# A change to a kernel

A Trainium2 kernel in Tile. Each change is traced through the code before it is run; then its result is given, and at the end why.

## The kernel

This version passes the check below. Parts that the changes do not touch are left out, as marked.

~~~python
import math
from contextlib import ExitStack
import numpy as np
import concourse.bass as bass
import concourse.tile as tile
from concourse import mybir
from concourse.masks import make_identity
from concourse._compat import with_exitstack
F32 = mybir.dt.float32
I32 = mybir.dt.int32
AF = mybir.ActivationFunctionType
ALU = mybir.AluOpType
AX = mybir.AxisListType
PSUM = bass.MemoryType.PSUM
P = 128
D = 256
H = 16
HD = 16
PW = 32
NE = 64
TOPK = 6
CAP = 96
F = 128
SF = 512
LN_EPS = 1e-5
LAMBDA_INIT = 0.8 - 0.6 * math.exp(-0.3 * 0)
LOW = -1.0e30
LOWER = -3.0e38
XPW = D + NE
# ... lines 30 to 53 left out
):
    nc = tc.nc
    B, T, _ = x.shape
    S = cond.shape[1]
    NI = T // P
    NT = B * T
    assert T == 2 * P and S <= P
    const = ctx.enter_context(tc.tile_pool(name="const", bufs=1))
    dram = ctx.enter_context(tc.tile_pool(name="dram", bufs=1, space=bass.MemoryType.DRAM))
    xp = dram.tile([NT + CAP, XPW], F32, name="xp")
    acc = [dram.tile([NT + CAP, D], F32, name=f"acc{n}") for n in range(2)]
    x2T_d = dram.tile([D, NT], F32, name="x2T_d")
    ident = const.tile([P, P], F32, name="ident")
    make_identity(nc, ident)
    def weights(src, name, pool=const):
        k, m = src.shape
        t = pool.tile([P, k // P, m], F32, name=name)
        nc.sync.dma_start(out=t, in_=src.rearrange("(c p) m -> p c m", p=P))
        return t
    def row(src, name):
        n = src.shape[0]
        t = const.tile([P, n], F32, name=name)
        nc.scalar.dma_start(out=t, in_=src.unsqueeze(0).to_broadcast([P, n]))
        return t
    w_qkv = weights(qkv_w, "w_qkv")
    b_qk = row(qkv_b[: 2 * D], "b_qk")
    cosr = const.tile([P, NI, HD], F32, name="cosr")
    sinr = const.tile([P, NI, HD], F32, name="sinr")
# ... lines 82 to 93 left out
    bv = const.tile([P, 2, D // P], F32, name="bv")
    nc.scalar.dma_start(out=bv[:, 0, :], in_=qkv_b[2 * D :].rearrange("(c p) -> p c", p=P))
    nc.scalar.dma_start(out=bv[:, 1, :], in_=xin_b[2 * D :].rearrange("(c p) -> p c", p=P))
    mhalf = const.tile([P, 4], F32, name="mhalf")
    nc.gpsimd.memset(mhalf, -0.5)
    rank_i = const.tile([P, NT // P], I32, name="rank_i")
    nc.gpsimd.iota(rank_i, pattern=[[-P, NT // P]], base=NT, channel_multiplier=-1)
    rank = const.tile([P, NT // P], F32, name="rank")
    nc.vector.tensor_copy(rank, rank_i)
    slot_i = const.tile([P, 1], I32, name="slot_i")
    nc.gpsimd.iota(slot_i, pattern=[[0, 1]], base=0, channel_multiplier=1)
    slot_f = const.tile([P, 1], F32, name="slot_f")
    nc.vector.tensor_copy(slot_f, slot_i)
    zero = const.tile([P, XPW], F32, name="zero")
    nc.gpsimd.memset(zero, 0.0)
    nc.scalar.dma_start(out=xp[NT : NT + CAP, :], in_=zero[:CAP])
    for a in acc:
        nc.scalar.dma_start(out=a[NT : NT + CAP, :], in_=zero[:CAP, :D])
    lam_v = const.tile([P, 4, HD // 2], F32, name="lam_v")
    for n, v in enumerate(lams):
        nc.scalar.dma_start(out=lam_v[:, n, :], in_=v.unsqueeze(0).to_broadcast([P, HD // 2]))
    lam_p = const.tile([P, 2, HD // 2], F32, name="lam_p")
    lam_q = lam_v.rearrange("p (a b) d -> p a b d", b=2)
    nc.vector.tensor_mul(lam_p, lam_q[:, :, 0, :], lam_q[:, :, 1, :])
    lam_s = const.tile([P, 2], F32, name="lam_s")
    nc.vector.tensor_reduce(lam_s, lam_p, AX.X, ALU.add)
    lam_e = const.tile([P, 2], F32, name="lam_e")
    nc.scalar.activation(lam_e, lam_s, AF.Exp)
    lam = const.tile([P, 1], F32, name="lam")
    nc.vector.tensor_sub(lam, lam_e[:, 0:1], lam_e[:, 1:2])
    nc.vector.tensor_scalar(lam, lam, LAMBDA_INIT, 1.0 - LAMBDA_INIT, ALU.add, ALU.mult)
    coef = const.tile([P, 2, H], F32, name="coef")
    nc.vector.memset(coef[:, 0, :], 1.0 - LAMBDA_INIT)
    nc.vector.tensor_copy(coef[:, 1, :], lam.to_broadcast([P, H]))
    with (
        tc.tile_pool(name="bps", bufs=1, space=PSUM) as bps,
        tc.tile_pool(name="bsb", bufs=1) as bsb,
    ):
        for n, (w, b) in enumerate(((w_out, b_out), (w_xout, b_xout))):
            ps = bps.tile([P, D], F32, name=f"bps{n}")
            for c in range(D // P):
                nc.tensor.matmul(
                    ps,
                    lhsT=bv[:, n, c : c + 1].to_broadcast([P, P]),
# ... lines 138 to 141 left out
            if n == 0:
                nc.vector.tensor_add(b, ps, b)
            else:
                more = bsb.tile([P, D], F32, name="more")
                nc.vector.tensor_sub(lam, coef[:, 0, 0:1], coef[:, 1, 0:1])
                nc.vector.tensor_scalar(more, ps, lam, None, ALU.mult)
                nc.vector.tensor_add(b, more, b)
    class InOrder:
        def __init__(self, engine):
            self.engine, self.last = engine, None
        def __getattr__(self, name):
            f = getattr(self.engine, name)
            def call(*args, **kwargs):
                ins = f(*args, **kwargs)
                if self.last is not None:
                    tc.add_manual_dep(
                        ins.ins,
                        self.last.name,
                        mybir.DependencyInfo(
                            mybir.DependencyClass.NoSync, mybir.DependencyReason.DATA
                        ),
                        reason="program order",
                    )
                self.last = ins.ins
                return ins
            return call
    pe, dve, act, pool = (InOrder(e) for e in (nc.tensor, nc.vector, nc.scalar, nc.gpsimd))
    ffn = ctx.enter_context(tc.tile_pool(name="ffn", bufs=2))
    scp = ctx.enter_context(tc.tile_pool(name="scp", bufs=2, space=PSUM))
    trp = ctx.enter_context(tc.tile_pool(name="trp", bufs=4, space=PSUM))
    def bank():
        return trp.tile([P, 512], F32, tag="tr", name="tr")
    GROUP = 4
    NR = CAP // 8
    found = [const.tile([P, CAP + GROUP * P], F32, name=f"found{n}") for n in range(2)]
    nc.gpsimd.memset(found[0], 0.0)
    def best_round(step, dst, src):
        n, out = divmod(step, 2)
        if out == 0:
            dve.max(dst[:, 8 * n : 8 * n + 8], src)
        elif n < NR - 1:
            dve.match_replace(
                out=src,
                in_to_replace=dst[:, 8 * n : 8 * n + 8],
                in_values=src,
                imm_value=-1.0,
            )
    TB = min(512, NT)
    NQ = TB // P
    NBLK = NT // TB
    ys, whole = {}, set()
    def shared(ypool):
        def load(k):
            t = ffn.tile([P, D // P, TB], F32, tag="x2T", name="x2T")
            nc.sync.dma_start(
                out=t,
                in_=x2T_d[:, k * TB : (k + 1) * TB].rearrange("(c p) t -> p c t", p=P),
            )
            return t
        def gelu(hp, gT):
            act.activation(gT, hp[:, :, :TB], AF.Gelu_apprx_tanh)
        def keep(k, q2, ps):
            if q2 == 0:
                ys[k] = ypool().tile([P, NQ, D], F32, tag="y", name="y")
            act.copy(ys[k][:, 2 * q2 : 2 * q2 + 2, :], ps)
            if 2 * q2 + 2 == NQ:
                whole.add(k)
        before = None
        loaded = {0: load(0)}
        gTs = {}
        for k in range(NBLK + 1):
            for f2 in range(2):
                if k == NBLK:
                    continue
                if f2 == 1 and k + 1 < NBLK:
                    loaded[k + 1] = load(k + 1)
                if before:
                    before()
                hp = scp.tile([P, 2, 512], F32, tag="sc", name="h")
                for f in range(2):
                    f0 = (2 * f2 + f) * P
                    for c in range(D // P):
                        pe.matmul(
                            hp[:, f, :TB],
                            lhsT=w_s1[:, c, f0 : f0 + P],
                            rhs=loaded[k][:, c, :],
# ... lines 228 to 230 left out
                gT = gTs[k, f2] = ffn.tile([P, 2, TB], F32, tag="gT", name="gT", bufs=4)
                before = lambda hp=hp, gT=gT: gelu(hp, gT)
                yield
            for q2 in range(NQ // 2):
                if k == 0:
                    continue
# ... lines 237 to 239 left out
                for q in range(2):
                    for f in range(SF // P):
                        pe.matmul(
                            ps[:, q, :],
                            lhsT=gTs[k - 1, f // 2][
# ... lines 245 to 254 left out
    with ExitStack() as one:
        pads = one.enter_context(tc.tile_pool(name="pads", bufs=1))
        wk = one.enter_context(tc.tile_pool(name="wk", bufs=2))
        small = one.enter_context(tc.tile_pool(name="small", bufs=2))
        hs = HD // 2
        TICKS = 16
        def padded(shape, name, n, ones=()):
            out = []
            for i in range(n):
                t = pads.tile(shape, F32, name=f"{name}{i}")
                nc.gpsimd.memset(t, 0.0)
                for view in ones:
                    nc.vector.memset(view(t), 1.0)
                out.append(t)
            return out
# ... lines 270 to 278 left out
        for i in range(2):
            t = pads.tile([P, NI, NE + 8], F32, name=f"vals{i}")
# ... lines 281 to 283 left out
        def both(v):
            return v.unsqueeze(1).to_broadcast([P, NI, v.shape[1]])
        class Batch:
            def __init__(self, b):
                self.b = b
                self.qk, self.v, self.xq, self.xk, self.xv, self.vals = (
                    p[b % len(p)] for p in (pad_qk, pad_v, pad_xq, pad_xk, pad_xv, all_vals)
                )
                self.ps = {}
                self.t = {}
                self.m1, self.e1, self.m2, self.e2 = 0, 10, 40, 50
                for tick, part, f, *args in self.steps():
                    plan.setdefault((TICKS * b + tick, part), []).append((f, args))
            def steps(self):
                b = self.b
                out = [
# ... lines 300 to 392 left out
            def transpose(self, key, src):
                src = src()
                ps = self.ps[key] = bank().rearrange("p (c t) -> p c t", c=D // P)
                for i in range(NI):
                    for c in range(D // P):
                        pe.transpose(
                            ps[:, c, i * P : (i + 1) * P], src[:, i, c * P : (c + 1) * P], ident
                        )
            def moved(self, key):
                t = self.t[key] = wk.tile([P, D // P, T], F32, tag="T2", name="T2", bufs=3)
                act.copy(t, self.ps.pop(key))
            def heads(self, key, gg, pad):
                ps = self.ps[key, gg] = bank().rearrange("p (g t) -> p g t", g=2)
                for g in range(2):
                    for i in range(NI):
                        h0 = 4 * (2 * gg + g)
                        pe.transpose(
                            ps[:, g, i * P : (i + 1) * P],
                            pad(i)[:, h0 : h0 + 4, :].rearrange("p h w -> p (h w)"),
                            ident,
                        )
            def heads_moved(self, key, gg):
                tag = "kT" if key == "kT" else "qT"
                t = self.t[key, gg] = wk.tile(
                    [P, 2, T], F32, tag=tag, name=tag, bufs=4 if tag == "kT" else 8
                )
                act.copy(t, self.ps.pop((key, gg)))
            def project(self, key, to, w):
                srcT = self.t.pop(key)
                ps = self.ps[to] = bank().rearrange("p (i m) -> p i m", i=NI)
                for i in range(NI):
                    for c in range(D // P):
                        pe.matmul(
                            ps[:, i, :],
                            lhsT=srcT[:, c, i * P : (i + 1) * P],
                            rhs=w[:, c, :],
                            start=(c == 0),
                            stop=(c == D // P - 1),
                        )
            def stats(self, n):
                r = self.x1 if n == 1 else self.xpt
                st = small.tile([P, NI, 6], F32, tag="st", name="st")
                self.mv = small.tile([P, NI, 2], F32, tag="mv", name="mv")
                for i in range(NI):
                    dve.bn_stats(st[:, i, :], r[:, i, :D])
                    dve.bn_aggr(self.mv[:, i, :], st[:, i, :])
                rs = small.tile([P, NI], F32, tag="rs", name="rs")
                pool.tensor_scalar(rs, self.mv[:, :, 1], LN_EPS, None, ALU.add)
                self.rstd = small.tile([P, NI], F32, tag="rstd", name="rstd")
                pool.tensor_tensor(self.rstd, rs, mhalf[:, :NI], ALU.pow)
            def normalise(self, n):
                r = self.x1 if n == 1 else self.xpt
                for i in range(NI):
                    dve.tensor_scalar(
                        r[:, i, :D],
                        r[:, i, :D],
                        self.mv[:, i, 0:1],
                        self.rstd[:, i : i + 1],
                        ALU.subtract,
                        ALU.mult,
                    )
            def load(self):
                self.xt = wk.tile([P, NI, D], F32, tag="xt", name="xt", bufs=3)
                nc.sync.dma_start(out=self.xt, in_=x[self.b].rearrange("(i p) d -> p i d", p=P))
            def project_qk(self, i):
                ps = self.ps["qk", i] = bank()
                for c in range(D // P):
                    pe.matmul(
                        ps,
                        lhsT=self.t["xT"][:, c, i * P : (i + 1) * P],
                        rhs=w_qkv[:, c, : 2 * D],
                        start=(c == 0),
                        stop=(c == D // P - 1),
                    )
            def project_v(self):
                self.project("xT", "v", w_qkv[:, :, 2 * D :])
            def rotate(self, i):
                if i == 0:
                    pool.memset(self.qk[:, :, 0, :, c0], 0.0)
                qkb = wk.tile([P, 2 * H, HD], F32, tag="qkb", name="qkb")
                dve.tensor_add(
                    qkb.rearrange("p a d -> p (a d)"), self.ps.pop(("qk", i)), b_qk
                )
                rc = wk.tile([P, 2 * H, HD], F32, tag="rc", name="rc", bufs=1)
                pool.tensor_mul(rc, qkb, cosr[:, i : i + 1, :].to_broadcast([P, 2 * H, HD]))
                pool.tensor_mul(qkb, qkb, sinr[:, i : i + 1, :].to_broadcast([P, 2 * H, HD]))
                c2 = rc.rearrange("p a (d two) -> p a two d", two=2)
                s2 = qkb.rearrange("p a (d two) -> p a two d", two=2)
                pf = self.qk[:, i].rearrange("p a h w -> p (a h) w")
                pool.tensor_sub(pf[:, :, : HD // 2], c2[:, :, 0, :], s2[:, :, 1, :])
                pool.tensor_add(pf[:, :, HD // 2 : HD], c2[:, :, 1, :], s2[:, :, 0, :])
            def bias_x(self):
                pool.tensor_add(self.xt, self.xt, both(b_out))
            def put_v(self):
                act.copy(
                    self.v[:, :, :, :HD].rearrange("p i h d -> p (i h) d"),
                    self.ps.pop("v").rearrange("p i (h d) -> p (i h) d", h=H),
                )
            def cond_transpose(self):
                ct = wk.tile([S, D], F32, tag="ct", name="ct")
                nc.sync.dma_start(out=ct, in_=cond[self.b])
                ps = self.ps["c"] = bank().rearrange("p (c t) -> p c t", c=2)
                for c in range(D // P):
                    pe.transpose(ps[:, c, :S], ct[:, c * P : (c + 1) * P], ident[:S, :S])
            def cond_moved(self):
                t = self.t["c"] = wk.tile([P, D // P, S], F32, tag="cT", name="cT", bufs=1)
                act.copy(t, self.ps.pop("c")[:, :, :S])
            def cond_project(self):
                kv = self.ps["kv"] = bank()
                for c in range(D // P):
                    pe.matmul(
                        kv[:S, :],
                        lhsT=self.t["c"][:, c, :],
                        rhs=w_xin[:, c, D:],
                        start=(c == 0),
                        stop=(c == D // P - 1),
                    )
            def put_kv(self):
                kvh = self.ps.pop("kv")[:S, :].rearrange("p (a h d) -> p a h d", a=2, h=H)
                bk = b_xqk[:S, D:].rearrange("p (h d) -> p h d", h=H)
                for s in range(2):
                    cols = slice(s * hs, (s + 1) * hs)
                    dve.tensor_add(self.xk[:S, s, :, cols], kvh[:, 0, :, cols], bk[:, :, cols])
                act.copy(self.xv[:S, :, :HD], kvh[:, 1])
            def keys_transpose(self, gg):
                ps = self.ps["k2", gg] = bank().rearrange("p (g t) -> p g t", g=4)
                for g2 in range(2):
                    for s in range(2):
                        h0 = 4 * (2 * gg + g2)
                        pe.transpose(
                            ps[:, 2 * g2 + s, :S],
                            self.xk[:S, s, h0 : h0 + 4, :].rearrange("p h w -> p (h w)"),
                            ident[:S, :S],
                        )
            def keys_moved(self, gg):
                if gg == 0:
                    self.kT2 = wk.tile([P, 4, 2, S], F32, tag="kT2", name="kT2")
                act.copy(
                    self.kT2[:, 2 * gg : 2 * gg + 2].rearrange("p g s k -> p (g s) k"),
                    self.ps.pop(("k2", gg))[:, :, :S],
                )
            def maxima(self, k):
                cross = k >= self.m2
                g, j0 = divmod(2 * (k - (self.m2 if cross else self.m1)), 4)
                sc = scp.tile([P, 2, 512], F32, tag="sc", name="sc")
                qT = self.t["yT" if cross else "qT", g // 2]
                mms = []
                for i in range(NI):
                    for j in range(2):
                        rows = slice(PW * (j0 + j), PW * (j0 + j + 1))
                        if cross:
                            rhs = self.kT2[rows, g].rearrange("p s k -> p (s k)")
                        else:
                            rhs = self.t["kT", g // 2][rows, g % 2, :]
                        n = 2 * S if cross else T
                        mms.append(
                            (
                                sc[:, j, i * n : (i + 1) * n],
# ... lines 551 to 577 left out
            def weights(self, k):
# ... lines 579 to 581 left out
                sc = scp.tile([P, 2, 512], F32, tag="sc", name="sc")
# ... lines 583 to 593 left out
                def read():
                    pt = wk.tile([P, 2, 512], F32, tag="pt", name="pt", bufs=4)
                    scale = 1.0 / math.sqrt(hs) if cross else HD**-0.5
                    act.activation(pt[:n], sc[:n], AF.Exp, scale=scale)
                    self.t["pt", g, j0] = pt
                return mms, read
            def values(self, g):
                gg, g2 = divmod(g, 2)
                if g2 == 0:
                    self.ps["av"] = trp.tile([P, 2, T], F32, tag="tr", name="av")
# ... lines 604 to 613 left out
            def values_moved(self, gg):
                ot = self.t["ot", gg] = wk.tile([P, 2, T], F32, tag="ot", name="ot", bufs=6)
                act.copy(ot, self.ps.pop("av"))
            def back(self, i):
                ps = self.ps["b", i] = bank()
                for g in range(4):
                    pe.transpose(
                        ps[:, g * P : (g + 1) * P],
                        self.t["ot", g // 2][:, g % 2, i * P : (i + 1) * P],
                        ident,
                    )
            def weigh(self, i):
                if i == 0:
                    self.at = wk.tile([P, NI, D], F32, tag="at", name="at")
                pw = self.ps.pop(("b", i)).rearrange("p (h w) -> p h w", h=H)
                rd = small.tile([P, H], F32, tag="rd", name="rd")
                dve.reciprocal(rd, pw[:, :, HD])
                dve.tensor_mul(
                    self.at[:, i, :].rearrange("p (h d) -> p h d", h=H),
                    pw[:, :, :HD],
                    rd.unsqueeze(2).to_broadcast([P, H, HD]),
                )
            def residual_1(self):
                self.x1 = wk.tile([P, NI, D], F32, tag="x1", name="x1", bufs=3)
                dve.tensor_add(self.x1, self.ps.pop("o"), self.xt)
            def put_q(self):
                ps = self.ps.pop("q")
                pool.memset(self.xq[:, :, :, HD : HD + 2], 0.0)
                for i in range(NI):
                    dve.tensor_add(
                        self.xq[:, i, :, :HD],
                        ps[:, i, :].rearrange("p (h d) -> p h d", h=H),
                        b_xqk[:, :D].rearrange("p (h d) -> p h d", h=H),
                    )
            def bias_x1(self):
                pool.tensor_add(self.x1, self.x1, both(b_xout))
            def xvalues(self, g):
                av = self.ps["av"] = trp.tile([P, 2, T], F32, tag="tr", name="av")
                pts = [self.t.pop(("pt", g, j0)) for j0 in (0, 2)]
                for s in range(2):
                    for j in range(4):
                        pe.matmul(
                            av[PW * j : PW * (j + 1), s, :],
                            lhsT=self.xv[:S, 4 * g + j, :],
                            rhs=pts[j // 2][:S, j % 2, s * T : (s + 1) * T],
                            start=True,
                            stop=True,
                        )
            def xvalues_moved(self, g):
                ot = self.t["ot", g] = wk.tile([P, 2, T], F32, tag="ot", name="ot", bufs=6)
                act.copy(ot, self.ps.pop("av"))
            def xback(self, i):
                for s in range(2):
                    ps = self.ps["xb", s] = bank()
                    for g in range(4):
                        pe.transpose(
                            ps[:, g * P : (g + 1) * P],
                            self.t["ot", g][:, s, i * P : (i + 1) * P],
                            ident,
                        )
            def xweigh(self, i):
                if i == 0:
                    self.at = wk.tile([P, NI, D], F32, tag="at", name="at")
                rd = small.tile([P, 2, H], F32, tag="rd2", name="rd2")
                parts = wk.tile([P, 2, D], F32, tag="parts", name="parts", bufs=1)
                for s in range(2):
# ... lines 680 to 686 left out
                    )
                pool.tensor_sub(self.at[:, i, :], parts[:, 0, :], parts[:, 1, :])
            def residual_2(self):
                self.xpt = wk.tile([P, NI, XPW], F32, tag="xpt", name="xpt")
                dve.tensor_add(self.xpt[:, :, :D], self.ps.pop("o"), self.x1)
            def router(self):
                lg = self.ps["lg"] = bank()[:, : NI * NE].rearrange("p (i e) -> p i e", i=NI)
                srcT = self.t.pop("x2T")
                for i in range(NI):
                    for c in range(D // P):
                        pe.matmul(
                            lg[:, i, :],
                            lhsT=srcT[:, c, i * P : (i + 1) * P],
                            rhs=w_router[:, c, :],
                            start=(c == 0),
                            stop=(c == D // P - 1),
                        )
            def sigmoid(self):
                self.sg = small.tile([P, NI, NE], F32, tag="sg", name="sg")
                act.activation(self.sg, self.ps.pop("lg"), AF.Exp, scale=-1.0)
            def route(self, n):
                sg, vl = self.sg, self.vals
                if n == 0:
                    dve.tensor_scalar(sg, sg, 1.0, None, ALU.add)
                    dve.reciprocal(sg, sg)
                elif n == 1:
                    dve.tensor_add(vl[:, :, :NE], sg, both(b_expert))
                    self.best = small.tile([P, NI, 8], F32, tag="best", name="best")
                    for i in range(NI):
                        dve.max(self.best[:, i, :], vl[:, i, :NE])
                    dve.memset(self.best[:, :, TOPK:], LOW)
                elif n == 2:
                    rest = small.tile([P, NI, NE + 8], F32, tag="rest", name="rest")
# ... lines 720 to 726 left out
                    sel = self.sel = small.tile([P, NI, NE], F32, tag="sel", name="sel")
                    dve.tensor_tensor(sel, vl[:, :, :NE], rest[:, :, :NE], ALU.not_equal)
                    kt = self.kt = small.tile([P, NI, NE], F32, tag="kt", name="kt")
                    own = rank[:, NI * self.b : NI * (self.b + 1)]
                    pool.tensor_mul(kt, sel, own.unsqueeze(2).to_broadcast([P, NI, NE]))
                elif n == 3:
                    dve.tensor_mul(sg, sg, self.sel)
                else:
                    tot = small.tile([P, NI], F32, tag="tot", name="tot")
                    dve.tensor_reduce(tot, sg, AX.X, ALU.add)
                    dve.tensor_scalar(tot, tot, 1e-20, None, ALU.add)
                    dve.reciprocal(tot, tot)
                    dve.tensor_mul(
                        self.xpt[:, :, D:], sg, tot.unsqueeze(2).to_broadcast([P, NI, NE])
                    )
                    nc.sync.dma_start(
                        out=xp[self.b * T : (self.b + 1) * T, :].rearrange(
                            "(i p) d -> p i d", p=P
                        ),
                        in_=self.xpt,
                    )
            def ranks(self):
                kps = self.ps["k"] = bank()[:, :P]
                pe.transpose(kps, self.kt.rearrange("p i e -> p (i e)"), ident)
            def ranks_moved(self):
                m, n = divmod(self.b, GROUP)
                at = CAP + n * P
                act.copy(found[m % 2][:, at : at + P], self.ps.pop("k"))
            def merge(self, n):
                m = self.b // GROUP
                best_round(n, found[(m + 1) % 2], found[m % 2])
            def store(self):
                cols = slice(self.b * T, (self.b + 1) * T)
                nc.sync.dma_start(
                    out=x2T_d[:, cols].rearrange("(c p) t -> p c t", p=P), in_=self.t["x2T"]
                )
                nc.sync.dma_start(
                    out=acc[0][cols, :].rearrange("(i p) d -> p i d", p=P),
                    in_=self.xpt[:, :, :D],
                )
                nc.sync.dma_start(
                    out=acc[1][cols, :].rearrange("(i p) d -> p i d", p=P),
                    in_=zero[:, :D].unsqueeze(1).to_broadcast([P, NI, D]),
                )
        batches = [Batch(b) for b in range(B)]
        ypools = []
        pieces = shared(lambda: ypools[0])
        def run(tick, part):
            for f, args in plan.pop((tick, part), ()):
                f(*args)
        for tick in range(min(plan)[0], max(plan)[0] + 1):
            run(tick, "pre")
            pairs = []
            for bt in batches:
                k = tick - TICKS * bt.b
                if bt.m1 <= k < bt.m1 + 8 or bt.m2 <= k < bt.m2 + 8:
                    pairs.append(bt.maxima(k))
                if bt.e1 <= k < bt.e1 + 8 or bt.e2 <= k < bt.e2 + 8:
                    pairs.append(bt.weights(k))
            for n in range(2):
                for mms, _ in pairs:
                    for dst, lhsT, rhs in mms[2 * n : 2 * n + 2]:
                        pe.matmul(dst, lhsT=lhsT, rhs=rhs, start=True, stop=True)
            for _, read in pairs:
                read()
            run(tick, "av")
            run(tick, "mm")
            if tick - TICKS * (B - 1) in (60, 64, 67, 71):
                next(pieces)
            run(tick, "post")
        assert not plan
    with ExitStack() as two:
        ypool = two.enter_context(tc.tile_pool(name="ypool", bufs=NBLK))
        ypools.append(ypool)
        wpool = two.enter_context(tc.tile_pool(name="wpool", bufs=1))
        ew = two.enter_context(tc.tile_pool(name="ew", bufs=2))
        wk = two.enter_context(tc.tile_pool(name="wk2", bufs=2))
        small = two.enter_context(tc.tile_pool(name="small2", bufs=3))
        m = B // GROUP
        half = found[m % 2]
        for n in range(2 * NR):
            best_round(n, half, found[(m - 1) % 2])
        merged = wpool.tile([NE, 2 * CAP], F32, name="merged")
        first = wpool.tile([NE, CAP], F32, name="first")
        nc.sync.dma_start(out=merged[:, CAP:], in_=half[NE:, :CAP])
        dve.tensor_copy(merged[:, :CAP], half[:NE, :CAP])
        for n in range(2 * NR):
            best_round(n, first, merged)
        EG = 4
        AHEAD = 8
        START = 10
        idx = wpool.tile([CAP, NE], I32, name="idx")
        def find():
            fps = bank()
            pe.transpose(fps[:CAP, :NE], first, ident[:NE, :NE])
            empty = wpool.tile([CAP, NE], F32, name="empty")
            dve.tensor_scalar(
                empty, fps[:CAP, :NE], 0.0, slot_f[:CAP, :], ALU.is_equal, ALU.mult
            )
            token = wpool.tile([CAP, NE], F32, name="token")
            dve.tensor_scalar(token, fps[:CAP, :NE], -1.0, float(NT), ALU.mult, ALU.add)
            dve.tensor_add(idx, token, empty)
        def gather(e):
            xs = wk.tile([CAP, XPW], F32, tag="xs", name="xs", bufs=AHEAD + 4)
            pool.indirect_dma_start(
                out=xs,
                out_offset=None,
                in_=xp[:, :],
                in_offset=bass.IndirectOffsetOnAxis(ap=idx[:, e : e + 1], axis=0),
            )
            return xs
        def expert_weights(eg):
            es = slice(eg * EG, (eg + 1) * EG)
            w1t = ew.tile([P, EG, D // P, F], F32, tag="w1t", name="w1t")
            nc.sync.dma_start(out=w1t, in_=w1[es].rearrange("e (c p) f -> p e c f", p=P))
            w2t = ew.tile([P, EG, D], F32, tag="w2t", name="w2t")
            nc.sync.dma_start(out=w2t, in_=w2[es].rearrange("e p d -> p e d"))
            return w1t, w2t
        class Pair:
            def __init__(self, n):
                self.es = (2 * n, 2 * n + 1)
            def turn(self):
                self.ps = bank()[:, : 4 * CAP].rearrange("p (e c t) -> p e c t", e=2, c=2)
                for k, e in enumerate(self.es):
                    for c in range(D // P):
                        pe.transpose(
                            self.ps[:, k, c, :],
                            gathered[e][:, c * P : (c + 1) * P],
                            ident[:CAP, :CAP],
                        )
            def turned(self):
                self.xsT = wk.tile([P, 2, D // P, CAP], F32, tag="xsT", name="xsT")
                dve.tensor_copy(self.xsT, self.ps)
            def up(self):
                self.ps = bank()[:, : 2 * CAP].rearrange("p (e t) -> p e t", e=2)
                for k, e in enumerate(self.es):
                    for c in range(D // P):
                        pe.matmul(
                            self.ps[:, k, :],
                            lhsT=weights_of[e // EG][0][:, e % EG, c, :],
                            rhs=self.xsT[:, k, c, :],
                            start=(c == 0),
                            stop=(c == D // P - 1),
                        )
            def gelu(self):
                self.hT = wk.tile([P, 2, CAP], F32, tag="hT", name="hT")
                act.activation(self.hT, self.ps, AF.Gelu_apprx_tanh)
            def down(self):
                self.ps = bank()[:CAP].rearrange("p (e d) -> p e d", e=2)
                for k, e in enumerate(self.es):
                    pe.matmul(
                        self.ps[:, k, :],
                        lhsT=self.hT[:, k, :],
                        rhs=weights_of[e // EG][1][:, e % EG, :],
                        start=True,
                        stop=True,
                    )
            def scatter(self):
                ye = wk.tile([CAP, 2, D], F32, tag="ye", name="ye", bufs=3)
                for k, e in enumerate(self.es):
                    dve.tensor_scalar(
                        ye[:, k, :],
                        self.ps[:, k, :],
                        gathered[e][:, D + e : D + e + 1],
                        None,
                        ALU.mult,
                    )
                    pool.indirect_dma_start(
                        out=acc[k][:, :],
                        out_offset=bass.IndirectOffsetOnAxis(ap=idx[:, e : e + 1], axis=0),
                        in_=ye[:, k, :],
                        in_offset=None,
                        compute_op=ALU.add,
                    )
        flat = out.flatten_outer_dims()
        def fetch(k):
            rows = slice(k * TB, (k + 1) * TB)
            sums = []
            for n in range(2):
                a = wk.tile([P, NQ, D], F32, tag=f"a{n}", name=f"a{n}")
                nc.sync.dma_start(out=a, in_=acc[n][rows, :].rearrange("(q p) d -> p q d", p=P))
                sums.append(a)
            return sums
        def finish(k, sums):
            y = ys[k]
            pool.tensor_add(sums[0], sums[0], sums[1])
            dve.tensor_add(y, y, sums[0])
            st = small.tile([P, NQ, 6], F32, tag="st", name="st")
            mv = small.tile([P, NQ, 2], F32, tag="mv", name="mv")
            for q in range(NQ):
                dve.bn_stats(st[:, q, :], y[:, q, :])
                dve.bn_aggr(mv[:, q, :], st[:, q, :])
            rs = small.tile([P, NQ], F32, tag="rs", name="rs")
            pool.tensor_scalar(rs, mv[:, :, 1], LN_EPS, None, ALU.add)
            rstd = small.tile([P, NQ], F32, tag="rstd", name="rstd")
            pool.tensor_tensor(rstd, rs, mhalf[:, :NQ], ALU.pow)
            off = small.tile([P, NQ], F32, tag="off", name="off")
            pool.tensor_tensor(off, mv[:, :, 0], rstd, ALU.mult)
            pool.tensor_scalar(off, off, -1.0, None, ALU.mult)
            o = wk.tile([P, NQ, D], F32, tag="o", name="o")
            def put():
                for q in range(NQ):
                    act.activation(
                        o[:, q, :],
                        y[:, q, :],
                        AF.Identity,
                        scale=rstd[:, q : q + 1],
                        bias=off[:, q : q + 1],
                    )
                rows = slice(k * TB, (k + 1) * TB)
                nc.sync.dma_start(out=flat[rows, :].rearrange("(q p) d -> p q d", p=P), in_=o)
            return put
        NP = NE // 2
        pairs = [Pair(n) for n in range(NP)]
        gathered, weights_of = {}, {}
        END = START + NP + 3
        puts, sums, done = [], {}, 0
        slot = 0
        more = True
        while more or done < NBLK or puts:
            n = slot - START
            if 0 <= n - 1 < NP:
                pairs[n - 1].turned()
            if 0 <= n - 2 < NP:
                pairs[n - 2].gelu()
            if 0 <= n - 3 < NP:
                pairs[n - 3].scatter()
            while puts:
                puts.pop(0)()
            if slot == 2:
                for eg in range(2):
                    weights_of[eg] = expert_weights(eg)
            if slot == START - 3:
                find()
                for e in range(AHEAD):
                    gathered[e] = gather(e)
            if slot >= END:
                for k in range(done, min(done + 2, NBLK)):
                    if k not in sums:
                        sums[k] = fetch(k)
                if done in whole:
                    puts.append(finish(done, sums[done]))
                    done += 1
            more = next(pieces, "end") != "end" if more else False
            if 0 <= n < NP:
                pairs[n].turn()
                for e in range(2 * n + AHEAD, min(2 * n + AHEAD + 2, NE)):
                    gathered[e] = gather(e)
            if 0 <= n - 1 < NP:
                pairs[n - 1].up()
            if 0 <= n - 2 < NP:
                pairs[n - 2].down()
                if n % 2 == 1 and (n - 2) // 2 + 2 < NE // EG:
                    eg = (n - 2) // 2 + 2
                    weights_of[eg] = expert_weights(eg)
            slot += 1
def _rotary(seq):
    freqs = np.power(
        np.float32(10000.0), np.arange(0, HD, 2, dtype=np.float32) / np.float32(HD)
    ).astype(np.float32)
    angles = (np.arange(seq, dtype=np.float32)[:, None] * freqs[None, :]).astype(np.float64)
    return [np.repeat(f(angles).astype(np.float32), 2, axis=1) for f in (np.cos, np.sin)]
def kernel(**inputs):
    import concourse.bacc as bacc
# ... lines 991 to 993 left out
    named = {
        "x": a["x"],
        "cond": a["ctx_1024"],
        "cos_t": cos,
        "sin_t": sin,
# ... lines 999 to 1011 left out
        "expert_b": a["L0_ffn_expert_bias"],
        "w1": a["L0_ffn_w1"],
        "w2": a["L0_ffn_w2"],
        "sw1T": a["L0_ffn_sw1"].T,
        "sw2T": a["L0_ffn_sw2"].T,
    }
    nc = bacc.Bacc("TRN2", target_bir_lowering=False, num_devices=1)
    arrays, aps = {}, {}
    for name, v in named.items():
        v = np.ascontiguousarray(v)
        arrays[f"in_{name}"] = v
        aps[name] = nc.dram_tensor(
            f"in_{name}", v.shape, mybir.dt.from_np(v.dtype), kind="ExternalInput"
        ).ap()
    out = nc.dram_tensor("out_0", a["x"].shape, F32, kind="ExternalOutput").ap()
    lams = [aps.pop(n) for n in ("lq1", "lk1", "lq2", "lk2")]
    with tile.TileContext(nc) as tc:
        tile_decoder_layer(tc, lams=lams, out=out, **aps)
# ... lines 1030 to 1032 left out
~~~

## The check

Each version is built for the chip and then run in the instruction-level simulator with its race detector on. The run must end, and the outputs must be finite and agree with the reference within bounds. A version can fail by a data race, a semaphore race, a deadlock, NaN or inf, wrong values, a read of memory that it has not written, or a refusal by the build. The simulator fills memory that was never written with NaN and refuses most reads of bytes that still belong to an earlier tile. Tile gives a tile its slot at its first write; tiles of one tag take their slots in the order in which the code first writes them, while other ready work may be reordered; a deadlock over slots is found when the kernel is built. The race detector takes semaphore waits and drains, with what follows from them, as order. Queue order serves between TensorE's matmuls and transposes, except in the row-tile case below; on another engine it does not order a compute instruction's write after an earlier compute instruction's read, whatever the distance. It also counts as data races, when nothing orders them, two engines on one PSUM bank and 32-partition quadrant, reads included; two matmuls from different row tiles of one tiling mode into one bank and quadrant; and two Pool instructions in which different Q7 cores both read or both write the same 16 partitions, the cores being counted from each operand's start partition. A wait on an engine's compute instruction covers its earlier compute instructions. Most reads of SBUF or PSUM bytes last written under another tensor's name are refused, padding included.

## Change 1, to the kernel above

~~~diff
--- before.py
+++ after.py
@@ -165,7 +165,9 @@
                 self.last = ins.ins
                 return ins
             return call
-    pe, dve, act, pool = (InOrder(e) for e in (nc.tensor, nc.vector, nc.scalar, nc.gpsimd))
+    pe, dve, act, pool, sp = (
+        InOrder(e) for e in (nc.tensor, nc.vector, nc.scalar, nc.gpsimd, nc.sync)
+    )
     ffn = ctx.enter_context(tc.tile_pool(name="ffn", bufs=2))
     scp = ctx.enter_context(tc.tile_pool(name="scp", bufs=2, space=PSUM))
     trp = ctx.enter_context(tc.tile_pool(name="trp", bufs=4, space=PSUM))
@@ -193,13 +195,17 @@
     def shared(ypool):
         def load(k):
             t = ffn.tile([P, D // P, TB], F32, tag="x2T", name="x2T")
-            nc.sync.dma_start(
+            sp.dma_start(
                 out=t,
                 in_=x2T_d[:, k * TB : (k + 1) * TB].rearrange("(c p) t -> p c t", p=P),
             )
             return t
         def gelu(hp, gT):
-            act.activation(gT, hp[:, :, :TB], AF.Gelu_apprx_tanh)
+            act.activation(
+                gT.rearrange("p f (q t) -> p f t q", q=NQ),
+                hp[:, :, :TB].rearrange("p f (t q) -> p f t q", q=NQ),
+                AF.Gelu_apprx_tanh,
+            )
         def keep(k, q2, ps):
             if q2 == 0:
                 ys[k] = ypool().tile([P, NQ, D], F32, tag="y", name="y")
@@ -453,7 +459,7 @@
                     )
             def load(self):
                 self.xt = wk.tile([P, NI, D], F32, tag="xt", name="xt", bufs=3)
-                nc.sync.dma_start(out=self.xt, in_=x[self.b].rearrange("(i p) d -> p i d", p=P))
+                sp.dma_start(out=self.xt, in_=x[self.b].rearrange("(i p) d -> p i d", p=P))
             def project_qk(self, i):
                 ps = self.ps["qk", i] = bank()
                 for c in range(D // P):
@@ -490,7 +496,7 @@
                 )
             def cond_transpose(self):
                 ct = wk.tile([S, D], F32, tag="ct", name="ct")
-                nc.sync.dma_start(out=ct, in_=cond[self.b])
+                sp.dma_start(out=ct, in_=cond[self.b])
                 ps = self.ps["c"] = bank().rearrange("p (c t) -> p c t", c=2)
                 for c in range(D // P):
                     pe.transpose(ps[:, c, :S], ct[:, c * P : (c + 1) * P], ident[:S, :S])
@@ -739,7 +745,7 @@
                     dve.tensor_mul(
                         self.xpt[:, :, D:], sg, tot.unsqueeze(2).to_broadcast([P, NI, NE])
                     )
-                    nc.sync.dma_start(
+                    sp.dma_start(
                         out=xp[self.b * T : (self.b + 1) * T, :].rearrange(
                             "(i p) d -> p i d", p=P
                         ),
@@ -757,14 +763,14 @@
                 best_round(n, found[(m + 1) % 2], found[m % 2])
             def store(self):
                 cols = slice(self.b * T, (self.b + 1) * T)
-                nc.sync.dma_start(
+                sp.dma_start(
                     out=x2T_d[:, cols].rearrange("(c p) t -> p c t", p=P), in_=self.t["x2T"]
                 )
-                nc.sync.dma_start(
+                sp.dma_start(
                     out=acc[0][cols, :].rearrange("(i p) d -> p i d", p=P),
                     in_=self.xpt[:, :, :D],
                 )
-                nc.sync.dma_start(
+                sp.dma_start(
                     out=acc[1][cols, :].rearrange("(i p) d -> p i d", p=P),
                     in_=zero[:, :D].unsqueeze(1).to_broadcast([P, NI, D]),
                 )
@@ -808,7 +814,7 @@
             best_round(n, half, found[(m - 1) % 2])
         merged = wpool.tile([NE, 2 * CAP], F32, name="merged")
         first = wpool.tile([NE, CAP], F32, name="first")
-        nc.sync.dma_start(out=merged[:, CAP:], in_=half[NE:, :CAP])
+        sp.dma_start(out=merged[:, CAP:], in_=half[NE:, :CAP])
         dve.tensor_copy(merged[:, :CAP], half[:NE, :CAP])
         for n in range(2 * NR):
             best_round(n, first, merged)
@@ -838,9 +844,9 @@
         def expert_weights(eg):
             es = slice(eg * EG, (eg + 1) * EG)
             w1t = ew.tile([P, EG, D // P, F], F32, tag="w1t", name="w1t")
-            nc.sync.dma_start(out=w1t, in_=w1[es].rearrange("e (c p) f -> p e c f", p=P))
+            sp.dma_start(out=w1t, in_=w1[es].rearrange("e (c p) f -> p e c f", p=P))
             w2t = ew.tile([P, EG, D], F32, tag="w2t", name="w2t")
-            nc.sync.dma_start(out=w2t, in_=w2[es].rearrange("e p d -> p e d"))
+            sp.dma_start(out=w2t, in_=w2[es].rearrange("e p d -> p e d"))
             return w1t, w2t
         class Pair:
             def __init__(self, n):
@@ -899,51 +905,59 @@
                         compute_op=ALU.add,
                     )
         flat = out.flatten_outer_dims()
-        def fetch(k):
-            rows = slice(k * TB, (k + 1) * TB)
-            sums = []
-            for n in range(2):
-                a = wk.tile([P, NQ, D], F32, tag=f"a{n}", name=f"a{n}")
-                nc.sync.dma_start(out=a, in_=acc[n][rows, :].rearrange("(q p) d -> p q d", p=P))
-                sums.append(a)
-            return sums
-        def finish(k, sums):
-            y = ys[k]
-            pool.tensor_add(sums[0], sums[0], sums[1])
-            dve.tensor_add(y, y, sums[0])
-            st = small.tile([P, NQ, 6], F32, tag="st", name="st")
-            mv = small.tile([P, NQ, 2], F32, tag="mv", name="mv")
-            for q in range(NQ):
-                dve.bn_stats(st[:, q, :], y[:, q, :])
-                dve.bn_aggr(mv[:, q, :], st[:, q, :])
-            rs = small.tile([P, NQ], F32, tag="rs", name="rs")
-            pool.tensor_scalar(rs, mv[:, :, 1], LN_EPS, None, ALU.add)
-            rstd = small.tile([P, NQ], F32, tag="rstd", name="rstd")
-            pool.tensor_tensor(rstd, rs, mhalf[:, :NQ], ALU.pow)
-            off = small.tile([P, NQ], F32, tag="off", name="off")
-            pool.tensor_tensor(off, mv[:, :, 0], rstd, ALU.mult)
-            pool.tensor_scalar(off, off, -1.0, None, ALU.mult)
-            o = wk.tile([P, NQ, D], F32, tag="o", name="o")
-            def put():
+        class Last:
+            def __init__(self, k):
+                self.k = k
+                self.rows = slice(k * TB, (k + 1) * TB)
+            def fetch(self):
+                self.sums = []
+                for n in range(2):
+                    a = wk.tile([P, NQ, D], F32, tag=f"a{n}", name=f"a{n}", bufs=3)
+                    sp.dma_start(
+                        out=a, in_=acc[n][self.rows, :].rearrange("(p q) d -> p q d", q=NQ)
+                    )
+                    self.sums.append(a)
+            def add(self):
+                pool.tensor_add(self.sums[0], self.sums[0], self.sums[1])
+            def stats(self):
+                y = ys[self.k]
+                dve.tensor_add(y, y, self.sums[0])
+                st = small.tile([P, NQ, 6], F32, tag="st", name="st")
+                mv = self.mv = small.tile([P, NQ, 2], F32, tag="mv", name="mv")
+                for q in range(NQ):
+                    dve.bn_stats(st[:, q, :], y[:, q, :])
+                    dve.bn_aggr(mv[:, q, :], st[:, q, :])
+            def scale(self):
+                rs = small.tile([P, NQ], F32, tag="rs", name="rs")
+                pool.tensor_scalar(rs, self.mv[:, :, 1], LN_EPS, None, ALU.add)
+                self.rstd = small.tile([P, NQ], F32, tag="rstd", name="rstd")
+                pool.tensor_tensor(self.rstd, rs, mhalf[:, :NQ], ALU.pow)
+            def shift(self):
+                self.off = small.tile([P, NQ], F32, tag="off", name="off")
+                dve.scalar_tensor_tensor(
+                    self.off, self.mv[:, :, 0], -1.0, self.rstd, ALU.mult, ALU.mult
+                )
+            def put(self):
+                o = wk.tile([P, NQ, D], F32, tag="o", name="o")
                 for q in range(NQ):
                     act.activation(
                         o[:, q, :],
-                        y[:, q, :],
+                        ys[self.k][:, q, :],
                         AF.Identity,
-                        scale=rstd[:, q : q + 1],
-                        bias=off[:, q : q + 1],
-                    )
-                rows = slice(k * TB, (k + 1) * TB)
-                nc.sync.dma_start(out=flat[rows, :].rearrange("(q p) d -> p q d", p=P), in_=o)
-            return put
+                        scale=self.rstd[:, q : q + 1],
+                        bias=self.off[:, q : q + 1],
+                    )
+                sp.dma_start(
+                    out=flat[self.rows, :].rearrange("(p q) d -> p q d", q=NQ), in_=o
+                )
         NP = NE // 2
         pairs = [Pair(n) for n in range(NP)]
         gathered, weights_of = {}, {}
+        last = [Last(k) for k in range(NBLK)]
         END = START + NP + 3
-        puts, sums, done = [], {}, 0
-        slot = 0
+        slot = steps = 0
         more = True
-        while more or done < NBLK or puts:
+        while more or steps < NBLK + 3:
             n = slot - START
             if 0 <= n - 1 < NP:
                 pairs[n - 1].turned()
@@ -951,8 +965,6 @@
                 pairs[n - 2].gelu()
             if 0 <= n - 3 < NP:
                 pairs[n - 3].scatter()
-            while puts:
-                puts.pop(0)()
             if slot == 2:
                 for eg in range(2):
                     weights_of[eg] = expert_weights(eg)
@@ -960,14 +972,22 @@
                 find()
                 for e in range(AHEAD):
                     gathered[e] = gather(e)
-            if slot >= END:
-                for k in range(done, min(done + 2, NBLK)):
-                    if k not in sums:
-                        sums[k] = fetch(k)
-                if done in whole:
-                    puts.append(finish(done, sums[done]))
-                    done += 1
-            more = next(pieces, "end") != "end" if more else False
+            if more and not (0 <= n < NP and n % 4 == 3):
+                more = next(pieces, "end") != "end"
+            if slot >= END and (steps >= NBLK or steps - 1 in whole or steps == 0):
+                for part, behind in (
+                    (Last.shift, 2),
+                    (Last.add, 0),
+                    (Last.stats, 1),
+                    (Last.scale, 1),
+                    (Last.put, 2),
+                ):
+                    if part is Last.add:
+                        for k in range(0 if steps == 0 else steps + 2, min(steps + 3, NBLK)):
+                            last[k].fetch()
+                    if 0 <= steps - behind < NBLK:
+                        part(last[steps - behind])
+                steps += 1
             if 0 <= n < NP:
                 pairs[n].turn()
                 for e in range(2 * n + AHEAD, min(2 * n + AHEAD + 2, NE)):
~~~

### Trace

1. Hunks in order.
- `sp` wraps `nc.sync` in `InOrder`: NoSync edges between SP DMA issues.
- `shared.load`: the `x2T` load goes through `sp`.
- `gelu`: `gT` is written through a `(q t)` view and `hp` read through a `(t q)` view; tags `gT`, `sc`.
- `Batch.load`, `cond_transpose`, `route`, `store`, `merged`, `expert_weights`: `sp` only.
- `fetch`/`finish` become `Last`: `a0`, `a1` get `bufs=3`; `acc` and `flat` use `(p q)`; `off` comes from one `scalar_tensor_tensor` on DVE; `o` is allocated in `put`.
- Loop: condition `steps < NBLK + 3`; `next(pieces)` is skipped when `n % 4 == 3`; five parts run with lags.

2. Do the token layouts agree? `TB = 512`, `NQ = 4`. Column `t*4+q` of `hp` lands in column `q*128+t` of `gT`. The slice of `gTs[k - 1, f // 2][` is left out. The printed `for q in range(2)` writes `ps[:, q, :]`, kept in `ys[k][:, 2 * q2 : 2 * q2 + 2, :]`. With one 128-column block per plane, `ys[k][p, q]` holds token `4p+q`. `"(p q) d -> p q d"` with `q=NQ` puts row `4p+q` at `[p, q]` in `fetch` and in `put`. Token 5 sits at p=1, q=1 in all three. The views cover all 2×512 elements once, with three free dims and fp32. Both banks of `hp` were already read in one instruction.

3. How many `next` calls does `shared` need? The printed f2 loop yields once per trip, and not for `k == NBLK`. The body end of the q2 loop (245 to 254) is left out. With one yield per q2 trip, k=0 gives calls 1-2 and block k≥1 gives calls 4k-1 to 4k+2, the last two finishing block k-1. The loops' total is then 4·NBLK, and the generator ends after that. Calls 1-4 fall in phase one, at ticks 60, 64, 67, 71. B is not printed. `half = found[m % 2]` with `m = B // GROUP` needs B a multiple of 4, and NBLK = B/2.

4. Where does the generator stand at `END = 10 + 32 + 3 = 45`? n = slot−10 is 3, 7, …, 31 at slots 13 to 41: eight skips. Slots 0 to 45 give 46−8 = 38 calls, call 42 at slot 45, then call s−3 at slot s. For NBLK ≤ 10 the generator has ended by then. For B=32, NBLK=16, 65 calls are needed and it runs to slot 68. In that case the gate is what paces the tail.

5. What does the gate test? `steps >= NBLK or steps - 1 in whole or steps == 0`. At step s, `stats` and `scale` take block s−1, `shift` and `put` take s−2, `add` takes s and touches only `self.sums`. For 1 ≤ s < NBLK, block s−1 is whole when `stats` reads `ys[self.k]`. At s = NBLK the first term is true, and `stats` runs on block NBLK−1 with no test of `whole`. Can that be early?

6. Last trips, NBLK = N. Block j is whole in call 4j+10 if `keep` precedes the yield (block N−1: the k=N pass has only two calls). So block N−2 is whole at call 4N−2, q2=0 of block N−1 is call 4N−1, and q2=1 is call 4N.
- For N=16, block j is whole at slot 4j+13. Unblocked, step s runs at slot 45+s and needs 4(s−1)+13 ≤ 45+s, so s ≤ 12.
- Step 13 needs block 12, whole at slot 61; step 14 runs at slot 65.
- Correction to the formula: block j is finished by pass k=j+1, calls 4k+1 and 4k+2, so it is whole at call 4j+6, slot 4j+9. Block 14 is whole at call 62 = 4N−2, slot 65.
- Redone: 4(s−1)+9 ≤ 45+s gives s ≤ 13, at slot 58. Step 14 needs block 13, slot 61. Step 15 needs block 14, slot 65.
- Slot 66: `next(pieces)` is call 63, which does q2=0 of block 15, creates `ys[15]` and copies planes 0:2. Then `steps = 16 >= NBLK` passes.
- `dve.tensor_add(y, y, self.sums[0])` is traced on all of `ys[15]`, shape [128, 4, 256]. Planes 2:4 are written only at call 64, slot 67.

7. What lies in planes 2:4 at that read? `ys[15]` gets its slot at the first `act.copy`, from `ypool` with `bufs=NBLK`, in SBUF released by phase one. Tile orders the later `act.copy` after the add as write-after-read, so the add reads 2 KiB per partition never written under `y`. That holds on every schedule: a refused read of earlier tiles' bytes, or NaN fill. If `keep` is deferred by one call, like `before`, the offsets shift together and slot 66's counterpart still sees only the first half or no `ys[15]`, the latter a build error. The old code tested `done in whole` for every block, and that test went with the removed lines.

8. Slots of `a0`, `a1`, `bufs=3`. Step 0 fetches 0, 1, 2. Step 1 fetches `range(3, 4)`, block 3, the fourth `a0` tile, traced before `Last.stats` of block 0. Its slot frees after that DVE add, which needs fetch 0 and `add` 0, both earlier. Can SP stall against it? Later SP items include `load(k+1)` and `put`; the DVE add of block 0 depends on `ys[0]`, already whole. `put` 0 is issued at step 2, behind fetch 4, which needs `stats` 1; that needs earlier work only. No cycle forms. Every block is fetched once, the last at step N−3.

9. Small tiles, `bufs=3`: `mv` of block k is written at step k+1 and last read by `shift` at k+2; `rstd` the same, read by `put` at k+2. Two are live at most. `scalar_tensor_tensor` has two fp32 SBUF inputs starting at partition 0, and computes (mean·−1)·rstd as before. Steps NBLK+1 and NBLK+2 finish `put` of the last block.

10. Space: two more tiles of 4 KiB per partition. The total cannot be formed without B and the omitted tiles.

11. `sp` edges follow trace order, and data dependencies also point backward in trace order. `expert_weights` at `bufs=2` waits for `up`/`down` matmuls traced earlier, which do not need later SP loads. The phase-one order depends on `steps`, which is left out. The scatters end at slot 44, before the first `fetch` at 45, and Tile tracks the `acc` tiles.

12. Weighing. Layout, slots and operands close. The printed gate leaves `stats` of block NBLK−1 unguarded. It is harmless when the generator ends before the tail catches up, and a certain fault when it does not. The old loop's `done in whole` test suggests the tail does overlap the generator, and the eight skips push it later. For N=16 the read of half-written `ys[15]` follows. B is not printed, so a pass stays possible; the forecast is a read of memory not yet written under `y`.

Verdict before the run: it reads memory that it has not written, or goes out of bounds (chance of passing: 33 in 100).

### Result

The version read memory that it had not written, or went out of bounds.

~~~text
RuntimeError: Attempt to read data for sbuf tensor y_21404 (id: 2636) accessed memory that's potentially conflicting with
  - pad_v1_181 (line 270, id: 40)
~~~

## Trying a fix

Step 7, with steps 5 and 6, found this: `y_21404` (id 2636) is the last block's `y` tile, read by `stats` at `steps == NBLK`, and `pad_v1_181` (id 40) is the phase-one owner of unwritten bytes. The gate must require `NBLK - 1 in whole` there.

~~~diff
--- before.py
+++ after.py
@@ -975,5 +975,5 @@
             if more and not (0 <= n < NP and n % 4 == 3):
                 more = next(pieces, "end") != "end"
-            if slot >= END and (steps >= NBLK or steps - 1 in whole or steps == 0):
+            if slot >= END and (steps > NBLK or steps - 1 in whole or steps == 0):
                 for part, behind in (
                     (Last.shift, 2),
~~~

At `steps == NBLK` the gate now waits for block `NBLK - 1`, so both `keep` calls are traced before `stats` reads the tile. The generator still advances after slot 41, so the loop ends; steps `NBLK + 1` and `NBLK + 2` only finish older blocks. No tile, count or space total changes. Remaining risks are the permuted layout, whose slice is partly left out, and a race the first fault hid; both look small. Chance of passing: 88 in 100.

The patched version passed the check.

The pass confirms the gate and cures the fault: both copies into the last `y` tile are traced before its add. It gives up only the early trip at `steps == NBLK`; no other printed place has this slip. The forecast's "steps `NBLK + 1` and `NBLK + 2` only finish older blocks" is false of the second: step `NBLK + 1` finishes block `NBLK - 1`, and step `NBLK + 2` runs no part. The patched version was not run on a chip.

## Why change 1 failed

The deciding rule comes from the check: most reads of bytes last written under another tensor's name are refused. The message names no instruction. The patch changes only when the trip at `steps == NBLK` may run, and in that trip the add in `stats` is the first to read all of the last `y` tile. The earlier kernel had the same add, protected by `if done in whole`.

By the code a chip would be harmed too (not run): the statistics of planes 2:4 come from stale bytes, and the later `act.copy` overwrites their sums, spoiling 256 output rows.

The trace in hindsight. The verdict before the run was right. Step 5 found the unguarded `stats`, and steps 6 and 7 followed it to the read.

Step 6's "whole in call 4j+10" and "block 12, whole at slot 61" were false and corrected there, on its premise that `keep` precedes the yield: call 4j+6, slot 57. So were "slot 4j+13", "s ≤ 12" and "step 14 runs at slot 65", which on the same premise became slot 4j+9, s ≤ 13 and slot 61. Step 9's "Steps NBLK+1 and NBLK+2 finish `put`" is false: the last `put` is at step NBLK+1, and step NBLK+2 runs no part.

Steps 2, 3, 4 and 6 rested on left-out lines (the `gTs` slice, the q2 yields) and on an example NBLK of 16. The result settles that the generator was unfinished, and that the read is refused rather than met with NaN. The patched version supports the layouts, slots and space of steps 2, 8 and 10.

To carry over. When a tail is split into lagged steps behind one readiness gate, evaluate the gate at the boundary step for each lag, and check that the last block's reader still waits until every partial write of its tile has been traced.
